# A change to a kernel

A Trainium2 kernel in raw Bass. Each change is traced through the code before it is run; then its result is given, and at the end why.

## The inputs

From the reference program:

~~~python
kernel_name = 'mk_cond_resid_d1_seqx_r2_324d77'
_drawn_inputs = setup_inputs
def setup_inputs(seed: int=0):
    np.random.seed(seed)
    _w = jnp.asarray
    def _rec_inputs():
        import jax
        import jax.numpy as jnp
        _rk = jax.random.key(seed)
        x = 7.22e-05 + 1 * jax.random.normal(jax.random.fold_in(_rk, 1), (16, 512, 1024), jnp.float32)
        _lenS = 512 - jax.random.randint(jax.random.fold_in(_rk, 7), (16,), 0, max(1, 512 // 4) + 1, jnp.int32)
        _lenS2 = 512 - jax.random.randint(jax.random.fold_in(_rk, 8), (16,), 0, max(1, 512 // 4) + 1, jnp.int32)
        cond_2048 = jax.random.bernoulli(jax.random.fold_in(_rk, 11), 0.5063, (16, 1024)).astype(jnp.float32)
        return (x, cond_2048)
    x, cond_2048 = _rec_inputs()
    def _L0_cond_setup():
        import jax, jax.numpy as jnp
        import numpy as np
        NH = 8
        NEG = -1e+30
        key = jax.random.key(seed)
        k1, k2, k3, k4 = jax.random.split(key, 4)
        B, D, T = (4, 512, 1024)
        x = jax.random.normal(k1, (B, D, T), dtype=jnp.float32)
        mask = jax.random.randint(k2, (B, T), 0, 2).astype(jnp.float32)
        lim = float(np.sqrt(6.0 / (D + D)))
        Wq = jax.random.uniform(k3, (D, D), dtype=jnp.float32, minval=-lim, maxval=lim)
        Wo = jax.random.uniform(k4, (D, D), dtype=jnp.float32, minval=-lim, maxval=lim)
        return {'x': x, 'mask': mask, 'Wq': Wq, 'Wo': Wo}
    _L0_cond_all = _L0_cond_setup()
    _L0_cond_in = {k: v for k, v in _L0_cond_all.items() if k in ('Wq', 'Wo')}
    del _L0_cond_all
    return {'x': x, 'cond_2048': cond_2048, 'L0_cond_Wq': _L0_cond_in['Wq'], 'L0_cond_Wo': _L0_cond_in['Wo']}
def setup_inputs(seed=0):
    import zlib
    import numpy as np
    out = dict(_drawn_inputs(seed))
    spreads = {}
    factors = {}
    for name, (base, spread) in spreads.items():
        noise = np.random.default_rng([zlib.crc32(name.encode()), seed]).standard_normal(out[name].shape)
        drawn = base * np.exp(spread * noise) if base else spread * noise
        out[name] = jnp.asarray(drawn.astype(out[name].dtype))
    for name, factor in factors.items():
        out[name] = (out[name] * factor).astype(out[name].dtype)
    return out
~~~

## The kernel

This version passes the check below. Parts that the changes do not touch are left out, as marked.

~~~python
from contextlib import ExitStack
import concourse.bass as bass
from concourse import mybir
P = 128
F32 = mybir.dt.float32
F32R = mybir.dt.float32r
BF16 = mybir.dt.bfloat16
F16 = mybir.dt.float16
I32 = mybir.dt.int32
ALU = mybir.AluOpType
ACT = mybir.ActivationFunctionType
AX = mybir.AxisListType
HEADS = 8
DK = 64
PAIRS = HEADS // 2
NEG = -1e30
SLOTS = 4
OPA, OPB, OPY, OPX = range(4)
PAIR_STEPS = [
    ((0, 0), (0, 1), "proj", (2, 1)), ((0, 3), (0, 4), "proj", (3, 0)), ((1, 0), (1, 1), "proj", (3, 1)),
    ((1, 3), (1, 4), "out", 0), ((2, 0), (2, 1), "out", 1), ((2, 3), (2, 4), "out", 2), ((3, 0), (3, 1), "out", 3),
    ((3, 3), (3, 4), "out", 4),
    ((4, 3), (4, 3), "proj", (4, 0)), ((4, 4), (4, 4), "proj", (4, 1)), ((5, 3), (5, 4), "proj", (5, 0)),
    ((6, 0), (6, 1), "proj", (5, 1)), ((7, 0), (7, 1), "proj", (6, 0)), ((7, 3), (7, 4), "w", 0)]
V_STEPS = {1: ((0, 2, 1), (0, 3, 0)), 2: ((4, 0, 0), (4, 0, 1)), 3: ((5, 0, 0), (5, 1, 0)), 4: ((6, 3, 0), (6, 4, 0))}
XT_STEPS = [(1, 2, 1), (2, 2, 1), (3, 2, 1), (4, 1, 0), (4, 2, 1)]
XBAR_STEP = (6, 2, 1)
LAST_W_AT = ((6, 4), (7, 0))
LAST_W_PART_AT = [(7, 1, 1), (7, 2, 0), (7, 4, 0), (7, 4, 0), (7, 4, 1)]
MT_AT = 1
CTX_HIGH_AT = {(0, 4): 3, (4, 1): 0, (4, 4): 1, (6, 4): 2}
CTX_LOW_AT = {(1, 1, 0): 3, (4, 4, 0): 0, (5, 1, 0): 1, (7, 1, 0): 2}
RECIPROCAL_AT = [(2, 1), (2, 1), (2, 1), (2, 1)]
SCALE_AT = [(3, 0), (3, 1)]
MASKED_AT = [(0, 0), (0, 1)]
WO_HIGH_AT = [(0, 3), (0, 4), (1, 0), (1, 1)]
WO_LOW_AT = [(1, 3), (1, 4), (2, 0), (2, 1)]
ADD_W_AT = [(0, 0), (0, 1), (0, 3), (0, 4), (1, 0)]
SCATTER_TAIL_AT = [(1, 1), (1, 3), (1, 4), (2, 0), (2, 1)]
GATHER_TAIL_AT = [(2, 3), (2, 4), (3, 0), (3, 1), (3, 3)]
SCATTER_AT = [(3, 4), (4, 0), (4, 1), (5, 0), (5, 1)]
TAIL_SUM_AT = [(4, 3), (4, 4), (5, 2), (5, 3), (5, 4)]
GATHER_AT = [(6, 0), (6, 1), (6, 3), (6, 4), (7, 0)]
SUM_AT = [(7, 1), (7, 2), (7, 3), (7, 4)]
FIRST_SUM_AT = [(0, 0), (0, 1), (0, 3), (0, 4)]
HOT_ROW_AT = [(0, 0), (0, 3), (1, 0), (1, 2), (1, 3), (1, 4), (2, 0), (2, 2), (2, 3), (2, 4), (3, 0), (3, 2), (3, 3), (3, 4)]
ORDER_AT = [(0, 1), (0, 4), (1, 1), (1, 3), (1, 4), (2, 0), (2, 1), (2, 3), (2, 4), (3, 0), (3, 1), (3, 3), (3, 4), (4, 0)]
FULL_PROJ_AT = [(0, 3), (1, 3), (2, 3), (4, 2), (4, 3), (5, 3), (6, 3), (7, 3)]
FULL_PROJ = [(2, 1), (3, 0), (3, 1), (4, 0), (4, 1), (5, 0), (5, 1), (6, 0)]
# ... lines 50 to 82 stand in the diff
IN_PLACE_POOL = {
    (0, 0): [("add_w", -1, 0), ("add_w", -1, 1)], (0, 2): [("scatter", -1, 5)], (0, 4): [("add_w", -1, 2), ("scatter", -1, 6)],
    (1, 0): [("add_w", -1, 3), ("scatter", -1, 7)], (1, 2): [("add_w", -1, 4)], (1, 4): [("scatter", -1, 8), ("scatter", -1, 9)],
    (2, 0): [("gather", 0, 5), ("gather", 0, 6), ("scatter", -1, 0)], (2, 4): [("gather", 0, 7), ("gather", 0, 8)],
    (3, 0): [("gather", 0, 9), ("sum_tokens", 0, 5)], (3, 2): [("scatter", -1, 1)], (3, 4): [("scatter", -1, 2), ("sum_tokens", 0, 6)],
    (4, 0): [("sum_tokens", 0, 7), ("gather", 2, 0)], (4, 2): [("scatter", -1, 3)], (4, 4): [("sum_tokens", 0, 8), ("gather", 2, 1)],
    (5, 0): [("sum_tokens", 0, 9)], (5, 2): [("scatter", -1, 4)], (5, 4): [("gather", 2, 2)],
    (6, 0): [("gather", 2, 3)], (6, 2): [("gather", 2, 4)], (6, 4): [("sum_tokens", 1, 1)],
    (7, 0): [("sum_tokens", 1, 2)], (7, 2): [("sum_tokens", 1, 3)], (7, 4): [("sum_tokens", 1, 4)]}
class Form:
    def __init__(self, name, NT, R, T, NP, NA, split, steps=()):
        self.name, self.NT, self.R, self.T = name, NT, R, T
        self.C = NT * R
        self.H = self.C // 2
        self.NTALL = -(-T // R)
        self.RL = T - R * (self.NTALL - 1)
        self.NTAIL = self.NTALL - NT
        self.NB = 3 if split else 2
        self.NP, self.NA = NP, NA
        self.split = split
        self.keeps_q = split and self.C <= 540
        self.steps = steps
        self.in_place = bool(steps)
        self.SU = len(steps) if steps else 2 * NT
        pieces = [piece for _, group in steps for piece in group]
        self.spare_red = sum(len(steps[j][1]) for j in REDUCE_ORDER[:REDUCE_ORDER.index(SPARE) + 1]) if steps else 0
        self.max_ends = [max((i + 1 for i, piece in enumerate(piece for j in REDUCE_ORDER for piece in steps[j][1]) if piece[0] == k),
                             default=0) for k in range(NT)] if steps else []
        self.EU = len(pieces) if steps else 2 * NT
        self.step_ends = [sum(len(group) for _, group in steps[:j + 1]) for j in range(len(steps))]
        self.tile_ends = [max((i + 1 for i, piece in enumerate(pieces) if piece[0] == k), default=2 * k + 2) for k in range(NT)]
        self.values_at = {2: [(1, k) for k in range(NT)]} if split else \
            {k: [(0, k - 1) if k else (1, NT - 1)] for k in range(NT)}
    def rows(self, k):
        return self.RL if k == self.NTALL - 1 else self.R
def in_place_jobs(has_prev, has_next):
    table = {(h, slot): [] for h in range(HEADS) for slot in range(1, 9)}
    for h, jobs in IN_PLACE_JOBS.items():
        for slot, name, arg, chunks in jobs:
            if name == "out" and not has_prev or name == "xT" and not has_next or not has_prev and (name, arg) in (("proj", (1, 1)), ("V", (0, 0)), ("V", (0, 1))):
                continue
            if name in ("proj", "V") and arg[0] >= PAIRS and not has_next:
                continue
            if has_prev or chunks is None or len(chunks) == 4:
                table[h, slot].append((0, name, arg, chunks))
            elif chunks[-1] == 3:
# ... lines 129 to 135 stand in the diff
        if h > 0 or has_prev:
            table[h, 4].insert(0, (0, "L", h - 1, None))
    if not has_prev:
        for i, at in enumerate(IN_PLACE_ORDER_AT):
            table[at].append((0, "order", 2 + i, None))
    return table
def misc_jobs(form, has_prev, has_next):
    NT = form.NT
    if form.in_place:
        return in_place_jobs(has_prev, has_next)
    table = {(h, k): [] for h in range(HEADS) for k in range(NT)}
    def whole(part, name, arg, at):
        table[at].append((part, name, arg, None))
    def in_chunks(name, arg, first, last):
        if first == last:
            table[first] += [(0, name, arg, (0, 1)), (1, name, arg, (2, 3))]
        else:
            table[first] += [(0, name, arg, (0,)), (1, name, arg, (1,))]
            table[last] += [(0, name, arg, (2,)), (1, name, arg, (3,))]
    if form.split:
        for h in range(HEADS):
            if h > 0 or has_prev:
                whole(1, "L", h - 1, (h, 2))
        for pair, places in V_STEPS.items():
            if pair < PAIRS or has_next:
                for i, (h, k, part) in enumerate(places):
                    whole(part, "V", (pair, i), (h, k))
        for first, last, name, arg in PAIR_STEPS:
            if (has_prev if name == "out" else name == "w" or arg[0] < PAIRS or has_next):
                in_chunks(name, arg, *(LAST_W_AT if name == "w" and not has_next else (first, last)))
        if has_next:
            for k, (h, at, part) in enumerate(XT_STEPS):
                whole(part, "xT", k, (h, at))
        whole(XBAR_STEP[2], "xbar", 0, XBAR_STEP[:2])
        if not has_prev:
            for i, at in enumerate(ORDER_AT):
                whole(0, "order", 2 + i, at)
        for h in range(HEADS):
            if h < HEADS - 1 or has_next:
                whole(1, "mT", h + 1, (h, MT_AT))
        for jobs in table.values():
            jobs.sort(key=lambda entry: entry[0])
        return table
    for h in range(HEADS):
        if h % 2 == 1 and (h < 7 or has_next):
            whole(0, "V", ((h + 1) // 2, 0), (h, 0))
            whole(0, "V", ((h + 1) // 2, 1), (h, 1))
# ... lines 183 to 187 left out
    for at, pair in zip(FULL_PROJ_AT, FULL_PROJ):
        if at < (4, 0) or has_next:
            in_chunks("proj", pair, at, at)
    if has_next:
        for k in range(NT):
            whole(1, "xT", k, (3, k))
    whole(0, "xbar", 0, (7, 1))
# ... lines 195 to 197 left out
    for jobs in table.values():
        jobs.sort(key=lambda entry: entry[0])
    return table
def pool_jobs(form, has_prev, has_next, has_third):
    NT, NTAIL = form.NT, form.NTAIL
    table = {(h, k): [] for h in range(HEADS) for k in range(NT)}
# ... lines 204 to 239 left out
    scatters = [steps[steps.index(at) + 2] for at in FULL_OUT_AT]
    gathers = [max(steps[steps.index(at) + 2], (1, 4)) for at in scatters]
# ... lines 242 to 253 left out
    table = {(h, k, a): [] for h in range(HEADS) for k in range(form.NT) for a in range(2)}
# ... lines 255 to 268 left out
def front_jobs(form):
    if form.in_place:
        return ([("xT", k, -1) for k in range(form.NT)] + [("proj", (0, 0), 0), ("proj", (0, 1), 0)]
                + [("V", (0, 0), 0), ("V", (0, 1), 0), ("proj", (1, 0), 0), ("order", 1, 0), ("proj", (1, 1), 0)]
                + [("first", 0, 0)] + [("mT", (0, part), 0) for part in range(len(ROW_PARTS))])
    return ([("xT", k, -1) for k in range(form.NT)] + [("proj", (0, 0), 0), ("proj", (0, 1), 0)]
            + [("V", (0, 0), 0), ("V", (0, 1), 0), ("proj", (1, 0), 0)]
            + ([("order", 1, 0)] if form.split else []) + [("proj", (1, 1), 0)]
            + [("proj", (2, 0), 0), ("mT", 0, 0)])
def tail_jobs(form):
    return [("L", -1, 0)] + ([] if form.split else [("out", k, 0) for k in range(form.NT)])
def with_banks(form, batches):
    def bankless(name):
        return form.split and not form.in_place and name == "mT"
    def give(ended, busy, soon):
        order = [k for k, job in ended if k not in busy]
        jobs = dict(ended)
        bank = order[-1] if soon and jobs[order[0]] and jobs[order[0]][0] == "L" else order[0]
        return bank, jobs[bank]
    def end(bank, job, ended):
        return [entry for entry in ended if entry[0] != bank] + [(bank, job)]
# ... lines 290 to 323 left out
        table, ended = give_table(misc_jobs(form, b > 0, b < batches - 1), ended if b == 0 else one_later(ended))
# ... lines 325 to 334 left out
def attention_kernel(nc, x_rows, mask_t, wq, wqT, woT, out_rows, B, T, D):
# ... lines 336 to 340 left out
    with ExitStack() as ctx:
# ... lines 342 to 349 left out
        S = ST + MX
# ... lines 351 to 369 left out
        proj_ready, v_ready, mT_ready = sem("proj_ready"), sem("v_ready"), sem("mT_ready")
# ... lines 371 to 376 left out
        mx_red, mcol_done, mrow_done, lo_done = sem("mx_red"), sem("mcol_done"), sem("mrow_done"), sem("lo_done")
# ... lines 378 to 401 left out
        for f, t in zip(forms, tensors):
# ... lines 403 to 439 left out
            keep("V", [P, 2, f.NT, P], F32)
# ... lines 441 to 499 left out
        def _(sp):
# ... lines 501 to 503 left out
            def body(f, t, plan):
                NT, R = f.NT, f.R
                def copy_operands(s, h):
                    slot, r0, stage = h % SLOTS, DK * (h % 2), (h // 2) % 2
# ... lines 508 to 511 left out
                    for op, half, src in ((OPA, 0, hi), (OPA, 1, lo), (OPB, 0, hi), (OPB, 1, hi), (OPY, 0, hi),
                                          (OPX, 0, lo)):
                        sp.dma_start(t["ops"][DK * half:DK * half + DK, slot, op, :].bitcast(F32),
                                     src.bitcast(F32)).then_inc(
                                       put_max_ops[slot] if op in (OPA, OPB) else put_score_ops[slot], 16)
                def put_max_row(s, h):
                    wait_alone(sp, mrow_done, s + 1, sp_passed)
# ... lines 519 to 653 left out
        def _(act):
            act.wait_ge(consts_made, 8)
            def body(f, t, plan):
# ... lines 657 to 681 left out
                def job(name, arg, bank, b, par):
                    if name == "xT":
# ... lines 684 to 689 left out
                    elif name == "xbar":
# ... lines 691 to 698 left out
                    elif name == "proj":
# ... lines 700 to 703 left out
                        for slot in ((2 * g) % SLOTS, (2 * g + 1) % SLOTS):
                            at_least(act, put_max_ops[slot], 64 * (2 * b + g // 2))
                            at_least(act, put_score_ops[slot], 32 * (2 * b + g // 2))
# ... lines 707 to 711 left out
                    elif name == "V":
# ... lines 713 to 717 left out
                        nc.scalar.copy(t["V"][:R, g % 2, 4 * part:4 * part + n, :],
# ... lines 719 to 729 left out
                def row_part(h, part, s, bank):
# ... lines 731 to 733 left out
                    nc.scalar.copy(t["ops"][DK:DK + 1, h % SLOTS, OPX, R * first:R * past],
                                   MB[bank][0:1, 0:R * (past - first)]).then_inc(mrow_done, 1)
                def max_row(h, b, s, bank):
# ... lines 737 to 739 left out
                    nc.scalar.copy(t["mrow"][:, h % 2, :], row).then_inc(mrow_done, 1)
# ... lines 741 to 759 left out
                    nc.scalar.add_instruction(mybir.InstLoadActFuncSet(
                        name=nc.get_next_instruction_name(), act_func_set_id=EXP_AND_LN))
                for k in range(f.NA):
                    zero_masked(0, k)
                if f.split:
                    keep_G(0, MX[0])
                for name, arg, bank, before in plan[0]:
                    if name == "mT" and f.in_place:
                        row_part(0, arg[1], 0, bank)
                    elif name == "mT":
                        max_row(0, 0, 0, bank)
                    elif name not in ("order", "first"):
                        job(name, arg, bank, 0 if name in ("proj", "V") else -1, 1)
                    if f.split and (name, arg) == ("xT", NT - 1):
                        keep_G(1, MX[1])
                    if f.in_place and (name, arg) == ("V", (0, 0)):
                        keep_G(2, ST[1])
                    if f.in_place and (name, arg) == ("proj", (1, 0)):
                        keep_G(3, ST[2])
                if f.split and not f.in_place:
                    keep_G(2, ST[0])
                    keep_G(3, ST[1])
                if f.split:
                    act.wait_ge(idx_made, 2)
                def exponentials(s, h, b, j, scores):
                    pieces = f.steps[j][1]
                    act.wait_ge(s_ready, f.SU * s + SCORE_ORDER.index(j) + 1)
                    for i, (k, q0, q1, c0) in enumerate(pieces):
                        n = NT * s + k
                        at_least(act, pv_done, n - f.NP + 1)
                        old = n - f.NP
                        at_least(act, pacc_step, (NT - 1) * (old // NT) + max(old % NT, 1))
                        nc.scalar.activation(t["Pt"][:R, n % f.NP, q0:q1],
                                             scores[:R, c0:c0 + q1 - q0], ACT.Exp,
                                             bias=t["kbias"][:R, b, k:k + 1], scale=SCALE).then_inc(exp_done, 1)
                def batch_in_place(b, par, table, has_prev, has_next):
                    def finish(h, slot):
                        for part, name, arg, chunks, bank, before, ends in table[h, slot]:
                            if not ends:
                                continue
                            if name == "L":
                                keep_sums(HEADS * b + arg, bank)
                            elif name == "mT":
                                row_part(arg[0], arg[1], HEADS * b + arg[0], bank)
                            elif name not in ("order", "first", "second"):
                                job(name, arg, bank, b, par)
                    for h in range(HEADS):
# ... lines 807 to 813 stand in the diff
                            if j == 3 and has_next and 2 <= h < 2 + f.NA:
                                zero_masked(b + 1, h - 2)
                            if not has_prev and h in (0, 1) and j in (1, 4):
                                wo_high(2 * h + (j == 4))
                            if j == 1 and h in IN_PLACE_CTX_HIGH_AT:
                                pair = IN_PLACE_CTX_HIGH_AT[h]
                                if pair < PAIRS - 1:
                                    ctx_high(b, pair)
                                elif has_prev:
                                    ctx_high(b - 1, pair)
                        for slot in (6, 7, 8):
                            finish(h, slot)
                def batch(b, par, table, has_prev, has_next):
                    if f.in_place:
                        batch_in_place(b, par, table, has_prev, has_next)
                        return
                    for h in range(HEADS):
                        s = HEADS * b + h
                        for k in range(NT):
                            if k == 1 and not f.split and (h > 0 or has_prev):
                                keep_ctx(s - 1, h - 1)
                            n = NT * s + k
                            at_least(act, pv_done, n - f.NP + 1)
                            ko, so = k - f.NP, s
                            while ko < 0:
                                ko, so = ko + NT, so - 1
                            at_least(act, pacc_step, (NT - 1) * so + max(ko, 1))
                            for half in range(2):
                                act.wait_ge(s_ready, 2 * n + half + 1)
                                nc.scalar.activation(t["Pt"][:R, (NT * s + k) % f.NP, half * H:half * H + H],
                                                     ST[(2 * (NT * h + k) + half) % 3][:R, 0:H], ACT.Exp,
                                                     bias=t["kbias"][:R, b, k:k + 1],
                                                     scale=SCALE).then_inc(exp_done, 1)
                            for part, name, arg, chunks, bank, before, ends in table[h, k]:
                                if not ends:
                                    continue
                                if name == "L":
                                    keep_sums(s - 1, bank)
                                elif name == "mT":
                                    max_row(arg, b, s + 1, bank)
                                elif name != "order":
                                    job(name, arg, bank, b, par)
                            if f.split and not has_prev and (h, k) in WO_HIGH_AT:
                                wo_high(WO_HIGH_AT.index((h, k)))
                            if f.split and (h, k) in CTX_HIGH_AT:
                                pair = CTX_HIGH_AT[h, k]
                                if pair < PAIRS - 1:
# ... lines 861 to 863 left out
                            if has_next and (h, k) in masked_at(f):
                                zero_masked(b + 1, masked_at(f).index((h, k)))
# ... lines 866 to 874 left out
        def _(dve):
# ... lines 876 to 898 left out
            def body(f, t, plan):
# ... lines 900 to 974 left out
                def reduce_step(s, h, j, scores):
                    turn = REDUCE_ORDER.index(j)
                    dve.wait_ge(mx_ready, f.SU * s + turn + 1)
                    for k, q0, q1, c0 in f.steps[j][1]:
                        seen = sum(piece[0] == k for i in REDUCE_ORDER[:turn] for piece in f.steps[i][1])
# ... lines 980 to 989 left out
                def job(name, arg, bank, b, par, s):
                    if name == "proj":
# ... lines 992 to 997 left out
                    elif name == "order":
# ... lines 999 to 1001 left out
                    elif name == "xT" and f.split:
# ... lines 1003 to 1092 left out
                    nc.vector.tensor_tensor(t["idx"][:R, 1:],
                                            ST[2][:R, NTALL:B * NTALL].rearrange("p (b i) -> p b i", b=B - 1),
                                            t["boff"][:R, 1:], ALU.add).then_inc(idx_made, 1)
                if f.in_place:
                    nc.vector.memset(t["mxp"][:, :, NT - 1, 2:3], -3e38).then_inc(pad_set, 1)
                for name, arg, bank, before in plan[0]:
                    if name == "mT" and f.in_place:
                        if arg[1] == 0:
                            for j in REDUCE_ORDER[3:]:
                                reduce_step(0, 0, j, S[f.steps[j][0]])
                        column_part(0, 0, arg[1])
                    elif name == "mT":
                        for m in range(2 * NT):
                            reduce_max(0, 0, m)
                    elif name == "first":
                        for j in REDUCE_ORDER[:2]:
                            reduce_step(0, 0, j, S[f.steps[j][0]])
                        reduce_step(0, 0, SPARE, MB[bank])
                    job(name, arg, bank, -1 if name == "xT" else 0, 1 if name == "xT" else 0, 0)
                    if f.split and (name, arg) == ("xT", NT - 1):
                        move_tables()
                    if f.split and (name, arg) == ("proj", (0, 0)):
                        hot_tiles(t["late_hot_tile"])
                    if f.split and (name, arg) == ("proj", (0, 1)):
                        hot_row_of(1)
                if not f.in_place:
                    for m in range(2 * NT):
                        reduce_max(1, 1, m)
                def batch_in_place(b, par, table, has_prev, has_next):
                    def finish(h, slot, names):
                        for part, name, arg, chunks, bank, before, ends in table[h, slot]:
                            if ends and name in names:
                                job(name, arg, bank, b, par, 0)
                    for h in range(HEADS):
                        s = HEADS * b + h
                        ahead = h < HEADS - 1 or has_next
                        for j, step in enumerate(REDUCE_ORDER):
                            slot = SCORE_ORDER.index(step) + 1
                            if step != SPARE:
                                finish(h, slot, ("out",))
                            if ahead:
                                if step == SPARE:
                                    bank = next(entry[4] for entry in table[h, 3] if entry[1] == "first")
                                reduce_step(s + 1, h + 1, step, MB[bank] if step == SPARE else S[f.steps[step][0]])
                                if step in COLUMN_AFTER:
                                    column_part(s + 1, h + 1, COLUMN_AFTER[step])
                            if step != SPARE:
# ... lines 1140 to 1156 stand in the diff
                            alone("w_part", k, b, par, 0)
                def batch(b, par, table, has_prev, has_next):
                    if f.in_place:
                        batch_in_place(b, par, table, has_prev, has_next)
                        return
                    extras = vector_jobs(f, has_prev, has_next)
                    late = []
                    for h in range(HEADS):
                        s = HEADS * b + h
                        for k in range(NT):
                            for a in range(2):
                                if h < HEADS - 2 or has_next:
                                    reduce_max(s + 2, h + 2, 2 * k + a)
                                done = [j for j in table[h, k] if j[1] in ("proj", "out", "xT", "order") and j[6]]
                                due = [j for j in done if j[0] == 0] if a == 1 else late
                                for part, name, arg, chunks, bank, before, ends in due:
                                    job(name, arg, bank, b, par, s - 1)
                                if a == 1:
                                    late = [j for j in done if j[0] == 1]
                                for name, arg in extras[h, k, a]:
                                    alone(name, arg, b, par, h - 1)
                                if f.split and not has_prev and a == 0 and (h, k) in HOT_ROW_AT:
                                    hot_row_of(2 + HOT_ROW_AT.index((h, k)))
                    assert not late
                def tail(jobs):
                    for name, arg, bank, before in jobs:
                        job(name, arg, bank, B, B % 2, HEADS * B - 1)
                        if name == "L":
                            if f.in_place:
                                correct(HEADS * B - 1, bank)
                                normalize(HEADS * B - 1)
                            else:
                                for quarter in range(4):
                                    alone("reciprocal", quarter, B, B % 2, -1)
                            for half in range(2):
                                alone("scale", half, B, B % 2, -1)
                            if f.split:
                                alone("ctx_low", PAIRS - 1, B, B % 2, -1)
                    if f.split:
                        for k, bank in enumerate(MX + ST):
                            finish_last(k, bank)
                run_batches(dve, f, plan, batch, tail)
            fitting_form(dve, body)
        @block.tensor
        def _(pe):
            pe.wait_ge(consts_made, 8)
            pe.wait_ge(mask_cast, 1)
# ... lines 1204 to 1210 left out
            def body(f, t, plan):
                NT, R, C, H, NTALL = f.NT, f.R, f.C, f.H, f.NTALL
                def order(b, bank, col):
# ... lines 1214 to 1225 left out
                order(0, ST[0], slice(0, NTALL))
# ... lines 1227 to 1235 left out
                else:
                    for k in range(KD):
                        at_least(pe, g_kept, k - 1)
                        make_G(k, MB[k % 2], range(KD))
                    pe.wait_ge(onehots_made, TT + 2)
                    for i in range(1, B):
                        order(i, ST[2], slice(i * NTALL, i * NTALL + NTALL))
                    pe.wait_ge(g_kept, KD)
                    pe.wait_ge(wqT_loaded, 16)
                def tile_cols(i):
                    return slice(R * i, R * i + R)
                def half_cols(i):
                    return slice(H * i, H * i + H)
                def pair_cols(i):
                    return slice(P * i, P * i + P)
                def max_scores(s, s4, h, m):
                    ops = t["ops"][:, h % SLOTS]
                    if m == 0:
                        pe.wait_ge(put_max_ops[h % SLOTS], 64 * (s4 + 1))
                    at_least(pe, mx_red, 2 * NT * s + m - 1)
                    nc.tensor.matmul(MX[m % 2][:R, 0:H], ops[:, OPA, tile_cols(m // 2)], ops[:, OPB, half_cols(m % 2)],
                                     start=True, stop=True).then_inc(mx_ready, 1)
                def scores(s, s2, h, k):
                    ops = t["ops"][:, h % SLOTS]
                    if k == 0:
                        pe.wait_ge(put_score_ops[h % SLOTS], 32 * (s // SLOTS + 1))
                        pe.wait_ge(mrow_put[h % 2], 16 * (s2 + 1))
                    banks, count = [], 2 * NT * HEADS
                    for half in range(2):
                        u = 2 * (NT * h + k) + half
                        banks.append(ST[u % 3])
                        last_user = u - 3 if u >= 3 else next(v for v in range(-1, -4, -1) if (count + v - u) % 3 == 0)
                        at_least(pe, exp_done, 2 * NT * (s - h) + last_user + 1)
                        nc.tensor.matmul(banks[half][:R, 0:H], ops[:, OPA, tile_cols(k)], ops[:, OPB, half_cols(half)],
                                         start=True, stop=False)
                    for half in range(2):
                        nc.tensor.matmul(banks[half][:R, 0:H], ops[:, OPY, tile_cols(k)], ops[:, OPX, half_cols(half)],
                                         start=False, stop=True).then_inc(s_ready, 1)
                def first_product(s, s4, h, j):
                    bank, pieces = f.steps[j]
                    ops = t["ops"][:, h % SLOTS]
                    if j == 0:
                        pe.wait_ge(put_max_ops[h % SLOTS], 64 * (s4 + 1))
                    at_least(pe, exp_done, f.EU * (s - 1) + f.step_ends[j])
                    for i, (k, q0, q1, c0) in enumerate(pieces):
                        last = nc.tensor.matmul(S[bank][:R, c0:c0 + q1 - q0], ops[:, OPA, tile_cols(k)], ops[:, OPB, q0:q1],
                                                start=(i == 0), stop=True, skip_group_check=True)
                    last.then_inc(mx_ready, 1)
                def second_product(s, h, j):
                    bank, pieces = f.steps[j]
                    ops = t["ops"][:, h % SLOTS]
                    if j == 0:
                        pe.wait_ge(put_score_ops[h % SLOTS], 32 * (s // SLOTS + 1))
                    if j < 2:
                        pe.wait_ge(mrow_done, 2 * s + j + 1)
                    for k, q0, q1, c0 in pieces:
                        last = nc.tensor.matmul(S[bank][:R, c0:c0 + q1 - q0], ops[:, OPY, tile_cols(k)], ops[:, OPX, q0:q1],
                                                start=False, stop=True, skip_group_check=True)
                    last.then_inc(s_ready, 1)
                def spare_piece(h, mb, both):
                    (k, q0, q1, c0), = f.steps[SPARE][1]
                    ops = t["ops"][:, h % SLOTS]
                    last = nc.tensor.matmul(mb[:R, c0:c0 + q1 - q0], ops[:, OPA, tile_cols(k)], ops[:, OPB, q0:q1],
                                            start=True, stop=not both)
                    if both:
                        last = nc.tensor.matmul(mb[:R, c0:c0 + q1 - q0], ops[:, OPY, tile_cols(k)], ops[:, OPX, q0:q1],
                                                start=False, stop=True)
                    last.then_inc(s_ready if both else mx_ready, 1)
                def values(s, tiles):
                    h, p = s % HEADS, s // 2
                    for k in tiles:
                        if k == 0:
                            pe.wait_ge(v_kept, 2 * p + 2)
                            at_least(pe, ctx_done, s)
                            pe.wait_ge(exp_done, f.EU * (s + 1))
                        for half in range(2):
                            last = nc.tensor.matmul(CT[DK * half:DK * half + DK, 0:H],
                                                    t["V"][:R, (h // 2) % 2, k, DK * (h % 2):DK * (h % 2) + DK],
                                                    t["Pt"][:R, (NT * s + k) % f.NP, half_cols(half)],
                                                    start=(k == 0), stop=(k == NT - 1))
                        last.then_inc(pv_done, 1)
                def times_values(s, p, h, k):
                    if k == 0:
                        at_least(pe, ctx_done if f.split else ct_kept, s)
                        at_least(pe, v_kept, 2 * p + 2)
                        if f.split:
                            at_least(pe, mrow_done, min(s + 3, HEADS * B))
                    for half in range(2):
                        pe.wait_ge(exp_done, 2 * (NT * s + k) + half + 1)
                        last = nc.tensor.matmul(CT[DK * half:DK * half + DK, 0:H],
                                                t["V"][:R, (h // 2) % 2, k, DK * (h % 2):DK * (h % 2) + DK],
                                                t["Pt"][:R, (NT * s + k) % f.NP, half_cols(half)],
                                                start=(k == 0), stop=(k == NT - 1))
                    last.then_inc(pv_done, 1)
                def bank_left(name, arg, b):
                    if name == "xT":
                        at_least(pe, xlo_done if f.split else xT_kept, NT * (b + 1) + arg + 1)
                    elif name == "xbar":
                        at_least(pe, xbar_kept, b + 1)
                    elif name == "w":
                        at_least(pe, w_kept, b + 1)
                    elif name == "first":
                        at_least(pe, mx_red, f.EU * (HEADS * b + arg) + f.spare_red)
                    elif name == "second":
                        at_least(pe, exp_done, f.EU * (HEADS * b + arg) + f.step_ends[SPARE])
                    elif name == "order":
                        at_least(pe, idx_made, arg + 1)
                    elif name == "proj":
                        at_least(pe, lo_done, 2 * (PAIRS * b + arg[0]) + arg[1] + 1)
                    elif name == "V":
                        at_least(pe, v_kept, 2 * (PAIRS * b + arg[0]) + arg[1] + 1)
                    elif name == "mT" and f.in_place:
                        at_least(pe, mrow_done, 2 * (HEADS * b + arg[0]) + arg[1] + 1)
                    elif name == "mT":
                        at_least(pe, mrow_done, HEADS * b + arg + 1)
# ... lines 1351 to 1366 left out
                def job(name, arg, bank, before, b, par, s, chunks=range(KD)):
# ... lines 1368 to 1370 left out
                    if name == "xT":
# ... lines 1372 to 1376 left out
                    elif name == "order":
                        late_order(arg, mb)
                    elif name in ("first", "second"):
                        spare_piece(arg % HEADS, mb, name == "second")
                    elif name == "xbar":
# ... lines 1382 to 1394 left out
                    elif name == "proj":
# ... lines 1396 to 1403 left out
                    elif name == "V":
# ... lines 1405 to 1424 left out
                    elif name == "mT":
                        pe.wait_ge(mcol_done, s + 1)
                        if f.split:
                            at_least(pe, ctx_done, s - 2)
                            at_least(pe, mrow_done, s)
# ... lines 1430 to 1448 left out
                for (name, arg, bank, before), (_, _, b) in zip(plan[0], front_jobs(f)):
                    if before:
                        bank_left(*before)
                    if f.split and (name, arg) == ("proj", (0, 0)):
                        pe.wait_ge(wlo_done, 1)
                    if name == "mT" and f.in_place and arg[1] == 0:
                        for j in REDUCE_ORDER[3:]:
# ... lines 1456 to 1461 left out
                    if name == "first":
                        pe.wait_ge(g_kept, KD)
                        for j in REDUCE_ORDER[:2]:
                            first_product(0, 0, 0, j)
                    job(name, arg, bank, None, b, b % 2, 0)
                    if f.split and name == "xT" and arg < KD:
                        make_G(1, MX[1], (arg,))
                    if f.in_place and name in ("proj", "V") and arg[0] == 0:
                        make_G(2 + (name == "V"), ST[1 + (name == "V")], (2 * arg[1], 2 * arg[1] + 1))
                if not f.in_place:
                    for m in range(2 * NT):
                        max_scores(1, 0, 1, m)
                        if f.split and m < 2 * KD:
                            if m == 0:
                                at_least(pe, mrow_done, 1)
# ... lines 1477 to 1483 left out
                def batch_in_place(b, par, table, has_prev, has_next):
                    def run(h, slot):
                        for part, name, arg, chunks, bank, before, ends in table[h, slot]:
                            job(name, arg, bank, before, b, par, HEADS * b + (arg if name == "L" else arg[0] if name == "mT" else h),
                                chunks or range(KD))
                    for h in range(HEADS):
# ... lines 1490 to 1494 left out
                        for j in SCORE_ORDER[:5]:
                            second_product(s, h, j)
                        for slot, j in enumerate(SCORE_ORDER[:5], 1):
                            run(h, slot)
                            if (h > 0 or has_prev) and slot <= 3:
                                values(s - 1, ((0, 1), (2,), (3, 4))[slot - 1])
                            next_head(j)
                        for slot in (6, 7, 8):
                            run(h, slot)
# ... lines 1504 to 1588 left out
~~~

## The check

Each version is built for the chip and then run in the instruction-level simulator with its race detector on. The run must end, and the outputs must be finite and agree with the reference within bounds. A version can fail by a data race, a semaphore race, a deadlock, NaN or inf, wrong values, a read of memory that it has not written, or a refusal by the build. The simulator fills memory that was never written with NaN and refuses most reads of bytes that still belong to an earlier tile.

## Change 1, to the kernel above

~~~diff
--- before.py
+++ after.py
@@ -50,33 +50,32 @@
 FULL_OUT_AT = [(0, 5), (0, 5), (0, 6), (0, 6), (0, 7), (0, 7), (1, 1), (1, 3)]
 STEPS_540 = [
     (0, ((0, 0, 270, 0), (1, 0, 242, 270))),
+    (None, ((4, 324, 540, 0),)),
     (1, ((0, 270, 540, 0), (2, 0, 242, 270))),
-    (None, ((4, 324, 540, 0),)),
     (2, ((1, 242, 540, 0), (3, 0, 176, 298))),
     (3, ((2, 242, 540, 0), (3, 176, 352, 298))),
     (4, ((3, 352, 540, 324), (4, 0, 324, 0)))]
-SPARE = 2
+SPARE = 1
 EXP_AND_LN = 6
-REDUCE_ORDER = (0, 1, 2, 3, 4, 5)
-SCORE_ORDER = (0, 1, 3, 4, 5, 2)
+REDUCE_ORDER = (0, 2, 1, 3, 4, 5)
+SCORE_ORDER = (0, 2, 3, 4, 5, 1)
 ROW_PARTS = ((0, 3), (3, 5))
 COLUMN_AFTER = {4: 0, 5: 1}
 IN_PLACE_JOBS = {
-    0: [(2, "V", (0, 0), None), (4, "V", (0, 1), None), (4, "proj", (1, 1), (0,)), (5, "proj", (1, 1), (1, 2)),
-        (6, "proj", (1, 1), (3,)), (6, "proj", (2, 0), (0,)), (7, "proj", (2, 0), (1, 2)), (8, "proj", (2, 0), (3,))],
-    1: [(2, "V", (1, 0), None), (4, "V", (1, 1), None), (4, "proj", (2, 1), (0,)), (5, "proj", (2, 1), (1, 2)),
-        (6, "proj", (2, 1), (3,)), (6, "out", 0, (0,)), (7, "out", 0, (1, 2)), (8, "out", 0, (3,))],
-    2: [(2, "out", 1, (0,)), (4, "out", 1, (1,)), (5, "out", 1, (2,)), (6, "out", 1, (3,)), (6, "out", 2, (0,)),
-        (7, "out", 2, (1, 2)), (8, "out", 2, (3,))],
-    3: [(2, "V", (2, 0), None), (4, "V", (2, 1), None), (4, "proj", (3, 0), (0,)), (5, "proj", (3, 0), (1, 2)),
-        (6, "proj", (3, 0), (3,)), (6, "out", 3, (0,)), (7, "out", 3, (1, 2)), (8, "out", 3, (3,))],
-    4: [(2, "proj", (3, 1), (0, 1)), (4, "proj", (3, 1), (2,)), (5, "proj", (3, 1), (3,)), (5, "out", 4, (0,)),
+    0: [(2, "V", (0, 0), None), (4, "proj", (1, 1), (0,)), (5, "proj", (1, 1), (1, 2)),
+        (6, "proj", (1, 1), (3,)), (6, "V", (0, 1), None), (6, "proj", (2, 0), (0,)), (7, "proj", (2, 0), (1, 2)), (8, "proj", (2, 0), (3,))],
+    1: [(2, "V", (1, 0), None), (4, "proj", (2, 1), (0,)), (5, "proj", (2, 1), (1, 2)), (6, "proj", (2, 1), (3,)),
+        (6, "V", (1, 1), None), (7, "out", 0, (0, 1)), (8, "out", 0, (2, 3))],
+    2: [(2, "out", 1, (0,)), (4, "out", 1, (1,)), (5, "out", 1, (2, 3)), (6, "out", 2, (0, 1)),
+        (7, "out", 2, (2,)), (8, "out", 2, (3,))],
+    3: [(2, "V", (2, 0), None), (4, "proj", (3, 0), (0,)), (5, "proj", (3, 0), (1, 2)), (6, "proj", (3, 0), (3,)),
+        (6, "V", (2, 1), None), (7, "out", 3, (0, 1)), (8, "out", 3, (2, 3))],
+    4: [(2, "proj", (3, 1), (0, 1)), (4, "proj", (3, 1), (2, 3)), (5, "out", 4, (0,)),
         (6, "out", 4, (1,)), (7, "out", 4, (2,)), (8, "out", 4, (3,))],
-    5: [(2, "xT", 0, None), (4, "xT", 1, None), (5, "xT", 2, None), (6, "V", (3, 0), None), (6, "xT", 3, None),
-        (7, "V", (3, 1), None), (7, "xT", 4, None), (8, "xbar", 0, None)],
-    6: [(2, "proj", (4, 0), (0, 1)), (4, "proj", (4, 0), (2, 3)), (5, "proj", (4, 1), (0, 1)), (6, "proj", (4, 1), (2, 3)),
-        (7, "proj", (5, 0), (0, 1)), (8, "proj", (5, 0), (2, 3))],
-    7: [(2, "w", 0, (0,)), (4, "w", 0, (1,)), (5, "w", 0, (2,)), (6, "w", 0, (3,))]}
+    5: [(2, "xT", 0, None), (4, "xT", 1, None), (6, "xT", 2, None), (6, "xbar", 0, None), (7, "xT", 3, None), (8, "xT", 4, None)],
+    6: [(2, "V", (3, 0), None), (4, "proj", (4, 0), (0, 1)), (5, "proj", (4, 0), (2, 3)), (6, "V", (3, 1), None),
+        (6, "proj", (4, 1), (0,)), (7, "proj", (4, 1), (1, 2)), (8, "proj", (4, 1), (3,))],
+    7: [(2, "w", 0, (0,)), (4, "w", 0, (1,)), (5, "w", 0, (2,)), (6, "w", 0, (3,)), (7, "proj", (5, 0), (0, 1)), (8, "proj", (5, 0), (2, 3))]}
 IN_PLACE_ORDER_AT = [(1, 2), (1, 3), (1, 4), (1, 5), (1, 6), (2, 2), (2, 3), (2, 4), (2, 5), (3, 2), (3, 3), (3, 4), (3, 6), (4, 2)]
 IN_PLACE_HOT_ROW_AT = [(0, 0), (0, 2), (1, 2), (1, 3), (1, 4), (1, 5), (2, 0), (2, 2), (2, 3), (2, 4), (2, 5), (3, 2), (3, 3), (3, 4)]
 IN_PLACE_CTX_HIGH_AT = {1: 3, 5: 0, 6: 1, 7: 2}
@@ -129,7 +128,7 @@
                 table[h, slot].append((0, name, arg, None))
         if h < HEADS - 1 or has_next:
             table[h, 3].insert(0, (0, "first", h + 1, None))
-        table[h, 2].insert(0, (0, "second", h, None))
+        table[h, 1].insert(0, (0, "second", h, None))
         if h < HEADS - 1 or has_next:
             table[h, 7].insert(0, (0, "mT", (h + 1, 0), None))
             table[h, 8].insert(0, (0, "mT", (h + 1, 1), None))
@@ -807,7 +806,7 @@
                         s = HEADS * b + h
                         for j in range(len(f.steps)):
                             if j == SPARE:
-                                bank = next(entry[4] for entry in table[h, 2] if entry[1] == "second")
+                                bank = next(entry[4] for entry in table[h, 1] if entry[1] == "second")
                             exponentials(s, h, b, j, MB[bank] if j == SPARE else S[f.steps[j][0]])
                             if j != SPARE:
                                 finish(h, SCORE_ORDER.index(j) + 1)
@@ -1140,17 +1139,19 @@
                                 finish(h, slot, ("proj", "xT", "order"))
                             if j == 4 and (h > 0 or has_prev):
                                 correct(s - 1, next(entry[4] for entry in table[h, 4] if entry[1] == "L"))
+                            if j == 5:
+                                finish(h, 6, ("proj", "out", "xT", "order"))
                             if j == 5 and (h > 0 or has_prev):
                                 normalize(s - 1)
                                 for half in range(2):
                                     alone("scale", half, b, par, h - 1)
                             if not has_prev and (h, j) in IN_PLACE_HOT_ROW_AT:
                                 hot_row_of(2 + IN_PLACE_HOT_ROW_AT.index((h, j)))
-                            if h in IN_PLACE_CTX_HIGH_AT and j == 2:
+                            if h in IN_PLACE_CTX_HIGH_AT and j == 3:
                                 pair = IN_PLACE_CTX_HIGH_AT[h]
                                 if pair < PAIRS - 1 or has_prev:
                                     alone("ctx_low", pair, b, par, h)
-                        for slot in (6, 7, 8):
+                        for slot in (7, 8):
                             finish(h, slot, ("proj", "out", "xT", "order"))
                     if not has_next:
                         for k in range(NT):
~~~

### Trace

1. The hunks in order.
- Hunk 1, `STEPS_540`: the spare step `(None, ((4, 324, 540, 0),))` moves from index 2 to 1, and the bank 1 step from 1 to 2. `SPARE` becomes 1, `REDUCE_ORDER` (0, 2, 1, 3, 4, 5), `SCORE_ORDER` (0, 2, 3, 4, 5, 1). `IN_PLACE_JOBS` moves V, proj, out, xT and xbar chunks between slots, touching the two-bank `MB` rotation.
- Hunk 2: the "second" job goes from slot 2 to slot 1.
- Hunk 3: ScalarE looks up the spare bank in `table[h, 1]`.
- Hunk 4: VectorE finishes slot 6 at j == 5, runs `ctx_low` at j == 3, and keeps 7 and 8 at the end.

2. Derived numbers. Group sizes are 2, 1, 2, 2, 2, 2, so `EU` = 11 and `step_ends` = 2, 3, 5, 7, 9, 11. `spare_red` sums steps 0, 2 and 1: 2 + 2 + 1 = 5. `bank_left` for "second" uses `step_ends[SPARE]` = 3, which is what ScalarE has incremented after steps 0 and 1. For "first" it uses 5, the VectorE count after the third reduction. Both follow the new order.

3. Does `mx_ready` still match? TensorE issues the next head's first products: slot 1 `next_head(0)`, slot 2 `next_head(2)`, slot 3 the "first" job from `run(h, 3)`, then `next_head(3)`, 4, 5. VectorE waits `f.SU * s + turn + 1` with turns 0, 2, 1, 3, 4, 5. The third increment is the spare piece on both sides. The front uses `REDUCE_ORDER[:2]` = 0, 2 and then SPARE, also matching. Closed.

4. Does `s_ready` match? TensorE issues `second_product` for 0, 2, 3, 4, 5 (increments 1 to 5), then `run(h, 1)` executes "second", the sixth. ScalarE at j = 1 waits for `SCORE_ORDER.index(1) + 1` = 6, and at j = 2 for 2. The spare product has no dependence on an exponential of its own head beyond its bank. Its bank is looked up in slot 1, where hunk 2 inserts it. No cycle appears here.

5. Are bank reuses in `first_product` safe? Step 2 uses bank 1 and waits `exp_done` at `EU * (s-1) + 5`, so ScalarE has passed steps 0, 1 and 2 of the old head. Step 0 waits for 2. The first matmul has `start=(i == 0)` and the second piece sits in other columns whose written bits were cleared by it; the Trainium skill's PSUM page describes that form of sharing. The piece ranges themselves are unchanged.

6. The row operand is next, since `second_product` was not edited. Writer: `row_part` copies `t["ops"][DK:DK + 1, h % SLOTS, OPX, R * first:R * past]` and does `.then_inc(mrow_done, 1)`. With R = 108 and `ROW_PARTS = ((0, 3), (3, 5))`, part 0 writes columns 0:324 and part 1 writes 324:540. Counts reached for head s are 2s + 1 and 2s + 2.
Reader: `if j < 2: pe.wait_ge(mrow_done, 2 * s + j + 1)`. The old calls for j = 0 and j = 1 waited 2s + 1 and 2s + 2. The new loop passes 0, 2, 3, 4, 5. Only j = 0 qualifies, waiting 2s + 1. What now waits for 2s + 2 before columns 324:540 are read?

7. First trip, s = 0. Step 0 reads OPX columns 0:270 and 0:242, inside part 0, covered by `mrow_done >= 1`. Step 2 reads `ops[:, OPX, 270:540]`, so 324:540 of partition 64 belongs to part 1. No wait for 2 is issued in `second_product(0, 0, 2)`. The `put_score_ops` wait sits at j == 0 and counts DMA pieces on partitions 0 to 63 of OPX and 0 to 63 of OPY, which are not this row.

8. Could another TensorE wait cover it? `bank_left` for "mT" waits `2 * (HEADS * b + arg[0]) + arg[1] + 1`, but only when a later job takes that bank. The front ends with ("mT", (0, 1)). If mT part 1 takes part 0's bank, its wait reaches 1, not 2. The next bank taker is "second" in `run(0, 1)`, issued after all five `second_product` calls. That is too late for steps 2, 3, 4 and 5. Lines 1490-1494 are left out and unchanged; nothing printed shows a wait there.

9. Middle trip, h = 2 preparing head 3. Slot 8 is mT (3, 1) first, then "out" 2 chunk 3, which continues in the bank it already holds. TensorE next issues head 3's step 0 after `mrow_done >= 2s + 1`, then step 2. ScalarE's part-1 copy starts only after the part-1 transpose result in PSUM, is executed on another engine, and its completion increments `mrow_done` to 2s + 2. TensorE consults that count nowhere in between. At h = 7 the pattern for the next batch is the same, with proj (5, 0) chunk 3 following mT.

10. Are other exponentials or reductions an indirect order? `exp_done` waits in `next_head` come after the five second products. The preceding head's waits precede part 1's copy. Architecture notes in the Trainium skill say the engines run in parallel and synchronize only through semaphores, so no queue order links ScalarE's write to TensorE's read. The suspicion leads to failure: unordered write and read of the same SBUF bytes.

11. Remaining places. VectorE's slot 6 finish at j == 5 follows its slot 5 finish; slots 7 and 8 stay after it. V (0, 1) at head 0 slot 6 precedes `values` of head 0 in head 1, which waits `v_kept` at 2p + 2. V (3, 1) at head 6 slot 6 precedes head 6's values in head 7. proj (5, 0) at head 7 ends before next batch head 0's (1, 1). The xbar job before xT 3 and 4 depends on lines left out, so nothing is concluded there. ScalarE's `ctx_high` at j == 1 now follows the spare exponentials, a timing change only from the printed lines.

12. Weighing. The missing wait for `mrow_done` 2s + 2 exists in each head, from the first one. Stale row bytes could follow if TensorE is really early, but the conflict on partition 64 of OPX, columns 324:540, is unordered whatever the timing and is met first by the race detector. The forecast is a data race between ScalarE's row copy and the step 2 second product.

Verdict before the run: it fails with a data race (chance of passing: 5 in 100).

### Result

The version failed with a data race.

~~~text
RaceCondition: Single-core race (core 0)
READ(small_ops) without proper synchronization with prior op WRITE(small_ops) which is Activation instruction #30, but this READ is only synchronized with Activation instructions through #29.
Prior Instruction I-15867 : ACT TensorCopy wait:S[mT_ready]>=2 out=[dt.float32r@small_ops_set+554904:[[8640, 1], [1, 216]]] in=[dt.float32@misc0_set:[[512, 1], [1, 216]]]  update:S[mrow_done]++1
Current Instruction I-58909 :  PE Matmult out=[dt.float32@scores1_set:[[512, 108], [1, 270]]] in=[dt.float32r@small_ops_set+1890:[[8640, 128], [1, 270]], dt.float32r@small_ops_set+1080:[[8640, 128], [1, 108]]] start_tensor_calc=False stop_tensor_calc=True tile_size=(128, 128) tile_position=(0, 0) 
~~~

## Trying a fix

Step 6 found this fault. The prior write at +554904 is `row_part` storing OPX columns 324:540 on partition 64; the `scores1_set` matmul reads OPX from +1890, columns 270:540. `if j < 2` skips step 2, so Activation #30 stays unawaited. Step 2 must wait for 2s + 2.

~~~diff
--- before.py
+++ after.py
@@ -1288,6 +1288,6 @@
                     if j == 0:
                         pe.wait_ge(put_score_ops[h % SLOTS], 32 * (s // SLOTS + 1))
-                    if j < 2:
-                        pe.wait_ge(mrow_done, 2 * s + j + 1)
+                    if j in SCORE_ORDER[:2]:
+                        pe.wait_ge(mrow_done, 2 * s + SCORE_ORDER.index(j) + 1)
                     for k, q0, q1, c0 in pieces:
                         last = nc.tensor.matmul(S[bank][:R, c0:c0 + q1 - q0], ops[:, OPY, tile_cols(k)], ops[:, OPX, q0:q1],
~~~

Steps 0 and 2 now wait for 2s + 1 and 2s + 2, the counts and issue positions that the first two second products had before. Both row parts precede every later product, the spare one included, and no new cycle appears. The remaining risk is a second fault hidden by the first: the spare exponentials of tile 4 run earlier, and the moved proj, V and xbar jobs meet left-out lines. That risk looks moderate. Chance of passing: 80 in 100.

The patched version passed the check.

The pass confirms that waiting for `mrow_done` 2s + 2 before step 2's second product orders the row write and its read. The patch cures the fault, restores the wait positions from before the change and gives up no part of the change. No printed line shows another place to mend. The moved jobs were tested only together, so no single hunk is proven, and the patched version was not run on a chip.

## Why change 1 failed

The rule, from the Trainium skill's architecture page, is that engines run in parallel and synchronize only through semaphores. Before the change, the call of `second_product` with j = 1 issued the wait for 2s + 2, second in the order, and TensorE's later products stood behind it. A chip could multiply stale row values into the scores (not run).

The trace in hindsight. The forecast of a data race was right. Step 6 decided it, by showing that only j = 0 still meets `j < 2`; step 7 followed it to step 2's columns. Step 9 has a slip: "with proj (5, 0) chunk 3 following mT"; the table gives `(8, "proj", (5, 0), (2, 3))`, so chunks 2 and 3 follow where `has_prev` holds, and in the first batch `table[h, slot].append((0, name, arg, None))` places all four chunks there. Steps 3, 9 and 10 rest partly on the left-out lines with `next_head`. The failing result settles step 8's doubt for head 0: no left-out wait ordered this read. The pass of the patched version settles, for the checker only, the doubts about the jobs that moved, xbar before xT 3 and 4 included.

To carry over. When steps are renumbered or reordered, check each wait guarded by a literal step index, such as `j < 2`, against the indices the loop now passes, and confirm that every read the wait used to protect is still ordered after its write, by that wait or by another.
